# A change to a kernel

A Trainium2 kernel in raw Bass. Each change is traced through the code before it is run; then its result is given, and at the end why.

## The inputs

From the reference program:

~~~python
kernel_name = 'mk_flamingo_gated_d4_seqx_r8_027d01'
~~~

The reference program's inputs, by name, type and shape:

~~~text
x: float32 [32, 128, 128]
ctx_1024: float32 [32, 77, 128]
g_xattn: float32 [4]
g_ffn: float32 [4]
L0_xattn_Wq: float32 [128, 128]
L0_xattn_bq: float32 [128]
L0_xattn_Wk: float32 [128, 128]
L0_xattn_bk: float32 [128]
L0_xattn_Wv: float32 [128, 128]
L0_xattn_bv: float32 [128]
L0_xattn_Wo: float32 [128, 128]
L0_xattn_bo: float32 [128]
L0_ffn_router_w: float32 [8, 128]
L0_ffn_w1: float32 [8, 128, 512]
L0_ffn_w2: float32 [8, 512, 128]
L1_xattn_sim_alpha: float32 [1]
L1_xattn_sim_beta: float32 [1]
L1_ffn_router_w: float32 [8, 128]
L1_ffn_router_b: float32 [8]
L1_ffn_w1: float32 [8, 128, 512]
L1_ffn_b1: float32 [8, 512]
L1_ffn_w2: float32 [8, 512, 128]
L1_ffn_b2: float32 [8, 128]
L1_ffn_gamma: float32 [128]
L1_ffn_beta: float32 [128]
L2_xattn_Wq: float32 [128, 128]
L2_xattn_Wk: float32 [128, 128]
L2_xattn_Wv: float32 [128, 128]
L2_xattn_Wo: float32 [128, 128]
L2_ffn_m1: float32 [128, 64]
L2_ffn_m2: float32 [64, 8, 64]
L2_ffn_mb: float32 [8, 64]
L2_ffn_w1: float32 [128, 8, 64]
L2_ffn_w2: float32 [64, 8, 128]
L2_ffn_b2: float32 [128]
L3_xattn_gamma_media: float32 [128]
L3_xattn_beta_media: float32 [128]
L3_xattn_gamma_lat: float32 [128]
L3_xattn_beta_lat: float32 [128]
L3_xattn_Wq: float32 [128, 1024]
L3_xattn_bq: float32 [1024]
L3_xattn_Wkv: float32 [128, 2048]
L3_xattn_bkv: float32 [2048]
L3_xattn_Wo: float32 [1024, 128]
L3_xattn_bo: float32 [128]
L3_ffn_Wg: float32 [128, 8]
L3_ffn_Ws1: float32 [128, 256]
L3_ffn_Ws3: float32 [128, 256]
L3_ffn_Ws2: float32 [256, 128]
L3_ffn_We1: float32 [8, 128, 256]
L3_ffn_We3: float32 [8, 128, 256]
L3_ffn_We2: float32 [8, 256, 128]
~~~

## The kernel

This version passes the check below. Parts that the changes do not touch are left out, as marked.

~~~python
from contextlib import ExitStack
import concourse.bass as bass
from concourse import mybir
ALU = mybir.AluOpType
ACT = mybir.ActivationFunctionType
AX = mybir.AxisListType
F32 = mybir.dt.float32
BF16 = mybir.dt.bfloat16
F32R = mybir.dt.float32r
B = 32
S = 128
D = 128
# ... lines 13 to 20 left out
E0, F0 = 8, 512
# ... lines 22 to 29 left out
HBATCH = B // HALVES
# ... lines 31 to 94 left out
    m.earlier = sb("earlier_rows", [128, 128], BF16)
# ... lines 96 to 106 left out
    m.psum = ctx.enter_context(nc.psum_tensor("psum", [128, 8, 512], F32))
# ... lines 108 to 277 left out
def head_attention(nc, m, sem, layer, w, r, clear):
# ... lines 279 to 295 left out
    EXP = LOGITS_STEPS[-1]
    PICK, COUNT = EXP + 1, EXP + 2
    SCATTER = COUNT + 1
# ... lines 299 to 301 left out
    with ExitStack() as ctx:
# ... lines 303 to 324 left out
        with nc.Block() as block:
# ... lines 326 to 445 left out
            def _(dve):
# ... lines 447 to 453 left out
                def step(b, par, front, middle, back, tail):
# ... lines 455 to 495 left out
                    if at == PICK:
                        dve.wait_ge(s["route_exp"], 1)
                        pick_first(nc, m, r, 0, link)
                    if at == COUNT:
# ... lines 500 to 505 left out
                    if at == COUNT + 1:
                        weigh_experts(nc, m, r, 0, link)
                    if at == COUNT + 2:
                        expert_of_tiles(nc, m, r, 0, link, s["route_known"])
# ... lines 510 to 525 left out
                    if at == PICK:
                        pick_second(nc, m, r, 0, link, s["route_picked"])
                    if at == COUNT:
                        slots_of_pairs(nc, m, r, 0, link, s["route_ranked"])
# ... lines 530 to 537 left out
            def _(pe):
# ... lines 539 to 563 left out
                def step(b, par, front, middle, back, tail):
# ... lines 565 to 581 left out
                    if tail:
# ... lines 583 to 587 left out
                        if at is not None and at - 1 == COUNT:
# ... lines 589 to 617 left out
                    if tail:
# ... lines 619 to 626 left out
                        if at == COUNT:
# ... lines 628 to 876 left out
        self.before = sb("before_in_batch", [S, E0, HBATCH])
# ... lines 878 to 909 left out
    link(nc.vector.tensor_tensor(pk, p, spread(r.top[:, k, :]), ALU.is_ge))
    link(nc.vector.tensor_tensor(pk, pk, down, ALU.mult))
    link(nc.vector.tensor_reduce(r.work[:, :], pk, AX.X, ALU.max))
    link(nc.vector.tensor_tensor(pk, pk, spread(r.work[:, :]), ALU.is_equal))
    if k == 0:
        link(nc.vector.scalar_tensor_tensor(p, pk, -4.0, p, ALU.mult, ALU.add))
def pick_second(nc, m, r, half, link, picked):
    pick_one(nc, m, r, half, 1, link)
    nc.vector.tensor_tensor(r.either[:, half, :].rearrange("p (b e) -> p b e", e=E0), r.pick[:, 0, :, :], r.pick[:, 1, :, :], ALU.add).then_inc(picked, 1)
def pick_experts(nc, m, r, half, link, picked):
    pick_first(nc, m, r, half, link)
    pick_second(nc, m, r, half, link, picked)
def weigh_experts(nc, m, r, half, link):
    gate = m.gate[:, 4 + r.layer:5 + r.layer]
    link(nc.vector.scalar_tensor_tensor(r.work[:, :], r.top[:, 0, :], 1e-9 if r.layer == 0 else 0.0, r.top[:, 1, :], ALU.add, ALU.add))
    link(nc.vector.reciprocal(r.rec[:, :], r.work[:, :]))
    link(nc.vector.tensor_scalar(r.rec[:, :], r.rec[:, :], gate, 1.0 if r.layer == 0 else 1.0 / 3.0, ALU.mult, ALU.mult))
    link(nc.vector.tensor_tensor(r.weight[:, half, :, :], r.top[:, :, :], r.rec[:, :].unsqueeze(1).to_broadcast([S, 2, HBATCH]), ALU.mult))
def place_in_slots(nc, m, r, half, link, ranked):
    rank_pairs(nc, m, r, link)
    slots_of_pairs(nc, m, r, half, link, ranked)
def rank_pairs(nc, m, r, link):
    by_expert = [S, E0, HBATCH]
    link(nc.vector.tensor_tensor_scan(r.upto[:, :, :].rearrange("p e b -> p (e b)"), m.continues[:, :],
                                      r.total[:, :, :].rearrange("p e b -> p (e b)"), 0.0, ALU.mult, ALU.add))
    link(nc.vector.tensor_scalar(r.count_i[:, :], r.upto[:, :, HBATCH - 1], float(SUB - 1), None, ALU.add))
    link(nc.vector.tensor_scalar(r.count_i[:, :], r.count_i[:, :], SUB.bit_length() - 1, None, ALU.logical_shift_right))
    link(nc.vector.tensor_copy(r.count[:, :], r.count_i[:, :]))
    link(nc.vector.tensor_tensor_scan(r.last[:, :], m.ones8[:, :], r.count[:, :], 0.0, ALU.mult, ALU.add))
    link(nc.vector.tensor_tensor(r.first[:, :], r.last[:, :], r.count[:, :], ALU.subtract))
    link(nc.vector.tensor_tensor(r.upto[:, :, :], r.upto[:, :, :], r.total[:, :, :], ALU.subtract))
    link(nc.vector.scalar_tensor_tensor(r.rank[:, :, :], r.first[:, :].unsqueeze(2).to_broadcast(by_expert), float(SUB), r.upto[:, :, :],
                                        ALU.mult, ALU.add))
    link(nc.vector.tensor_tensor(r.rank[:, :, :], r.rank[:, :, :], r.before[:, :, :], ALU.add))
def slots_of_pairs(nc, m, r, half, link, ranked):
    for k in range(2):
        link(nc.vector.tensor_tensor(r.product[:, :, :], r.rank[:, :, :].rearrange("p e b -> p b e"), r.pick[:, k, :, :], ALU.mult))
        link(nc.vector.tensor_reduce(r.slot_f[:, k, :], r.product[:, :, :], AX.X, ALU.add))
    nc.vector.tensor_copy(r.slot[:, half, :, :], r.slot_f[:, :, :]).then_inc(ranked, 1)
def expert_of_tiles(nc, m, r, half, link, known):
    link(nc.vector.tensor_tensor(r.passed[:, :, :], m.tile_number[:, :].unsqueeze(2).to_broadcast([1, SUBS, E0]),
                                 r.last[0:1, :].unsqueeze(1).to_broadcast([1, SUBS, E0]), ALU.is_ge))
    link(nc.vector.tensor_reduce(r.work_row[:, :], r.passed[:, :, :], AX.X, ALU.add))
    nc.vector.tensor_scalar(r.expert[:, half, :], r.work_row[:, :], float(E0 - 1), None, ALU.min).then_inc(known, 1)
def sparse_experts(nc, m, sem, layer, r, router_t, shared_weights, clear, out=None, tail=True):
    hidden = F0 if layer == 0 else F3
    chunks = hidden // 128
    sides = 1 if layer == 0 else 2
    shared = shared_weights is not None
    down_at = sides * hidden
    names = ("parts_ready var_ready sd_ready rstd_ready shift_ready xn_ready xt_in_psum xts_ready logits_in_psum "
             "exp_wanted exp_ready picked counted counts_read ranked tiles_known scale_ready "
             "sorted_t_in_psum sorted_t_ready hidden_in_psum silu_ready hidden_ready "
             "y_in_psum y_ready y_stored_0 y_stored_1 combined link "
             "shared_loaded shared_hidden shared_silu shared_hid_ready shared_y shared_added stored")
    s = {n: sem(f"{n}_ffn{layer}") for n in names.split()}
    scattered, gathered = m.scattered[layer], m.gathered[layer]
    tile_loaded = m.tile_loaded[layer]
    y_stored = [s[f"y_stored_{k}"] for k in range(2)]
    gate = m.gate[:, 4 + layer:5 + layer]
    LOADS = 3
    NTILES = HALVES * TILES
    LAG = 4
    PLACED = 1
    FIRST_GROUP = PLACED * PGROUPS
    with ExitStack() as ctx:
        def sb(name, shape, dtype=F32):
            return ctx.enter_context(nc.sbuf_tensor(f"{name}_ffn{layer}", shape, dtype))
        xn, xts, probs, top, either, slot, weight, expert = r.xn, r.xts, r.probs, r.top, r.either, r.slot, r.weight, r.expert
        xs = sb("sorted_rows", [128, DEPTH, TILE // 128, D])
        w = r.w_up if layer == 0 else sb("tile_weights_up", [128, DEPTH, TILE // SUB, down_at])
        w_down = r.w if layer == 0 else sb("expert_weights_down", [128, E0, chunks * D])
        xst = sb("sorted_transposed", [D, 2, TILE])
        silu = sb("silu", [128, 2, TILE]) if layer == 3 else None
        hid = sb("hidden", [128, 2, chunks, TILE])
        y = sb("expert_rows", [128, 2, TILE // 128, D])
        yg = r.gathered
        if shared:
            su, sd_ = sb("shared_w_up", [D, sides, hidden]), sb("shared_w_down", [128, chunks, D])
            ssilu = sb("shared_silu", [128, 2, GT])
# ... lines 990 to 996 stand in the diff
        with nc.Block() as block:
            @block.sync
            def _(sync):
                if shared:
                    ws1, ws3, ws2 = shared_weights
                    sync.dma_start(su[:, 0, :], ws1).then_inc(s["shared_loaded"], 16)
                    sync.dma_start(su[:, 1, :], ws3).then_inc(s["shared_loaded"], 16)
                    sync.dma_start(sd_[:, :, :], ws2.rearrange("(c f) d -> f c d", f=128)).then_inc(s["shared_loaded"], 16)
                def load_weights(n):
                    k, half, j = n % DEPTH, n // TILES, n % TILES
                    if j == 0:
                        wait(sync, s["tiles_known"], half + 1 - PLACED)
                    if n >= DEPTH:
                        sync.wait_ge(s["hidden_in_psum"], 2 * (n - DEPTH + 1))
                    for u in range(TILE // SUB):
                        e = sync.value_load(expert[0:1, half, j * 2 + u:j * 2 + u + 1], min_val=0, max_val=E0 - 1)
                        sync.dma_start(w[:, k, u, :], r.packed[bass.ds(e, 1), :, 0:down_at].rearrange("o p c -> p (o c)")).then_inc(tile_loaded[k], 16)
                def load_rows(n):
                    k, half, j = n % DEPTH, n // TILES, n % TILES
                    if j == 0:
                        sync.wait_ge(scattered[half], 16 * 2 * HBATCH)
                    if n >= DEPTH:
                        sync.wait_ge(s["sorted_t_in_psum"], n - DEPTH + 1)
                    sync.dma_start(xs[:, k, :, :], m.sorted_x[half][j * TILE:(j + 1) * TILE, :].rearrange("(u p) d -> p u d", p=128))\
                        .then_inc(tile_loaded[k], 16)
                early = DEPTH if layer == 0 else 3
                if layer == 3:
                    for n in range(early):
                        load_weights(n)
                for n in range(early):
                    load_rows(n)
                if layer == 3:
                    for e in range(E0):
                        sync.dma_start(w_down[:, e, :], r.packed[e][:, down_at:]).then_inc(m.experts_loaded[layer], 16)
                for n in range(early, NTILES):
                    load_weights(n)
                    load_rows(n)
                if out is not None:
                    for g in range(NGB):
                        sync.wait_ge(s["combined"], (g + 1) * GB)
                        if shared:
                            sync.wait_ge(s["shared_added"], g + 1)
                        rows = slice(g * GB, (g + 1) * GB)
                        sync.dma_start(out[rows].rearrange("b s d -> s b d"), m.x[:, rows, :]).then_inc(s["stored"], 16)
                    sync.wait_ge(s["stored"], 16 * NGB)
            @block.gpsimd
            def _(pool):
                clear(pool)
                for half in range(PLACED, HALVES):
                    pool.wait_ge(s["ranked"], half + 1 - PLACED)
                    for b in range(HBATCH):
                        for k in range(2):
                            nc.gpsimd.indirect_dma_start(m.sorted_x[half][:, :], bass.IndirectOffsetOnAxis(slot[:, half, k, b:b + 1], 0),
                                                         xn[:, half * HBATCH + b, :], None).then_inc(scattered[half], 16)
                for half in range(HALVES):
                    done = (half + 1) * TILES
                    pool.wait_ge(y_stored[0], 16 * ((done + 1) // 2))
                    pool.wait_ge(y_stored[1], 16 * (done // 2))
                    for b in range(HBATCH if tail or half < HALVES - 1 else 0):
                        n = half * HBATCH + b
                        if n >= 4:
                            pool.wait_ge(s["combined"], n - 3)
                        for k in range(2):
                            nc.gpsimd.indirect_dma_start(yg[:, n % 4, k, :], None, m.sorted_y[half][:, :],
                                                         bass.IndirectOffsetOnAxis(slot[:, half, k, b:b + 1], 0)).then_inc(gathered[n % 4], 16)
            @block.scalar
            def _(act):
                act.wait_ge(s["var_ready"], 1)
                nc.scalar.activation(m.sd[:, :], m.var[:, :], ACT.Sqrt, bias=m.eps[:, 0:1]).then_inc(s["sd_ready"], 1)
                def copy_group(g):
                    act.wait_ge(s["xt_in_psum"], g + 1)
                    if g >= 2 and not shared:
                        act.wait_ge(s["logits_in_psum"], g - 1)
                    at = FIRST_GROUP + g if shared else g % 2
                    nc.scalar.copy(xts[:, at * GT:(at + 1) * GT], m.psum[:, 4 + (g if g < 2 else 3 - g), :]).then_inc(s["xts_ready"], 1)
                preload(nc, m, ACT.Gelu if layer == 0 else ACT.Silu)
                def keep(n):
                    act.wait_ge(s["y_ready"], n + 1)
                    act.dma_start(m.sorted_y[n // TILES][n % TILES * TILE:(n % TILES + 1) * TILE, :].rearrange("(u p) d -> p u d", p=128), y[:, n % 2, :, :])\
                        .then_inc(y_stored[n % 2], 16)
                for n in range(NTILES):
                    par = n % 2
                    if n >= 3:
                        keep(n - 3)
                    if layer == 0:
                        if n >= 2:
                            act.wait_ge(s["y_in_psum"], n - 1)
                        for half in range(2):
                            act.wait_ge(s["hidden_in_psum"], n * 2 + half + 1)
                            nc.scalar.activation(hid[:, par, 2 * half:2 * half + 2, :].rearrange("p c t -> p (c t)"), m.psum[:, 2 * par + half, :],
                                                 ACT.Gelu).then_inc(s["hidden_ready"], 1)
                    else:
                        act.wait_ge(s["hidden_in_psum"], n * 2 + 1)
                        if n >= 1:
                            act.wait_ge(s["hidden_ready"], n)
                        nc.scalar.activation(silu[:, :, :].rearrange("p c t -> p (c t)"), m.psum[:, 2 * par, :], ACT.Silu).then_inc(s["silu_ready"], 1)
                    if n == 0:
                        copy_group(0)
                        copy_group(1)
                    if n in (1, 2):
                        copy_group(n + 1)
                    if n == PICK:
                        act.wait_ge(s["exp_wanted"], 1)
                        nc.scalar.activation(probs[:, LAST, :, :], probs[:, LAST, :, :], ACT.Exp,
                                             scale=1.0 if layer == 0 else -1.0).then_inc(s["exp_ready"], 1)
                for n in range(NTILES - 3, NTILES):
                    keep(n)
                if shared:
                    for g in range(NGB):
                        for c in range(chunks):
                            act.wait_ge(s["shared_hidden"], g * chunks + c + 1)
                            if g * chunks + c >= 2:
                                act.wait_ge(s["shared_hid_ready"], g * chunks + c - 1)
                            nc.scalar.activation(ssilu[:, c, :], m.psum[:, c, :], ACT.Silu).then_inc(s["shared_silu"], 1)
                if out is None:
                    preload(nc, m, ACT.Sqrt)
            @block.vector
            def _(dve):
                count_links = [0]
                def link(ins):
                    count_links[0] += 1
                    ins.then_inc(s["link"], 1)
                    dve.wait_ge(s["link"], count_links[0])
                def normalise(g):
                    for t in range(GB):
                        at = (FIRST_GROUP + g) * GB + t
                        ins = nc.vector.tensor_scalar(xn[:, at, :], m.x[:, at, :], m.rstd[:, at:at + 1], m.shift[:, at:at + 1], ALU.mult, ALU.add)
                    ins.then_inc(s["xn_ready"], 1)
                def route_last(n):
                    p = probs[:, LAST, :, :]
                    raw = logits_at.rearrange("p (b e) -> p b e", e=E0)
                    if n == WANT:
                        dve.wait_ge(s["logits_in_psum"], PGROUPS)
                        if layer == 0:
                            link(nc.vector.tensor_reduce(top[:, 0, :], raw, AX.X, ALU.max))
                            nc.vector.tensor_tensor(p, raw, top[:, 0, :].unsqueeze(2).to_broadcast([S, HBATCH, E0]), ALU.subtract).then_inc(s["exp_wanted"], 1)
                        else:
                            nc.vector.tensor_copy(p, raw).then_inc(s["exp_wanted"], 1)
                    if n == PICK:
                        dve.wait_ge(s["exp_ready"], 1)
# ... lines 1137 to 1154 stand in the diff
                    link(nc.vector.scalar_tensor_tensor(m.x[:, n, :], yg[:, n % 4, 0, :], weight[:, half, 0, b:b + 1], m.x[:, n, :], ALU.mult, ALU.add))
                    nc.vector.scalar_tensor_tensor(m.x[:, n, :], yg[:, n % 4, 1, :], weight[:, half, 1, b:b + 1], m.x[:, n, :], ALU.mult, ALU.add)\
                        .then_inc(s["combined"], 1)
                    if out is None:
                        dve.wait_ge(s["combined"], n + 1)
                        nc.vector.bn_stats(m.moments[:, n, :], m.x[:, n, :])
                def transposed(n):
                    dve.wait_ge(s["sorted_t_in_psum"], n + 1)
                    if n >= 2:
                        dve.wait_ge(s["hidden_in_psum"], (n - 1) * 2)
                    nc.vector.tensor_copy(xst[:, n % 2, :], m.psum[:, 6 + n % 2, 0:TILE]).then_inc(s["sorted_t_ready"], 1)
                def gated(n):
                    dve.wait_ge(s["hidden_in_psum"], n * 2 + 2)
                    dve.wait_ge(s["silu_ready"], n + 1)
                    if n >= 2:
                        dve.wait_ge(s["y_in_psum"], n - 1)
                    nc.vector.tensor_tensor(hid[:, n % 2, :, :].rearrange("p c t -> p (c t)"), silu[:, :, :].rearrange("p c t -> p (c t)"),
                                            m.psum[:, 2 * (n % 2) + 1, :], ALU.mult).then_inc(s["hidden_ready"], 1)
                variance_of_x(nc, m, dve, s["parts_ready"], s["var_ready"])
                if shared:
                    nc.vector.tensor_scalar(third[:, :], gate, 1.0 / 3.0, None, ALU.mult).then_inc(s["scale_ready"], 1)
                transposed(0)
                rstd_of_x(nc, m, dve, s["sd_ready"], s["rstd_ready"], s["shift_ready"])
                normalise(0)
                normalise(1)
                if layer == 3:
                    gated(0)
                transposed(1)
                normalise(2)
                normalise(3)
                for n in range(NTILES):
                    if n + 1 < NTILES and layer == 3:
                        gated(n + 1)
                    if n + 2 < NTILES:
                        transposed(n + 2)
                    dve.wait_ge(s["y_in_psum"], n + 1)
                    if n >= 2:
                        dve.wait_ge(y_stored[n % 2], 16 * (n // 2))
                    nc.vector.tensor_copy(y[:, n % 2, :, :], m.psum[:, 4 + n % 2, 0:TILE].rearrange("p (u d) -> p u d", d=D)).then_inc(s["y_ready"], 1)
                    done, at = (n - LAG) // TILES, (n - LAG) % TILES
                    if done >= 1 and at < HBATCH:
                        combine((done - 1) * HBATCH + at)
                    route_last(n)
                if shared:
                    dve.wait_ge(s["scale_ready"], 1)
                    for g in range(NGB + 1):
                        if g < NGB:
                            for c in range(chunks):
                                dve.wait_ge(s["shared_silu"], g * chunks + c + 1)
                                if g >= 2:
                                    dve.wait_ge(s["shared_y"], g - 1)
                                nc.vector.tensor_tensor(shid[:, g % 2, c, :], ssilu[:, c, :], m.psum[:, 2 + c, :], ALU.mult).then_inc(s["shared_hid_ready"], 1)
                        if g >= 1:
                            dve.wait_ge(s["shared_y"], g)
                            dve.wait_ge(s["combined"], B - HBATCH + max(0, g - 2) * 2)
                            xg = m.x[:, (g - 1) * GB:g * GB, :].rearrange("p b d -> p (b d)")
                            nc.vector.scalar_tensor_tensor(xg, m.psum[:, 4 + (g - 1) % 2, :], third[:, 0:1], xg, ALU.mult, ALU.add).then_inc(s["shared_added"], 1)
                            if g >= 2:
                                dve.wait_ge(s["shared_added"], g)
                                combine(B - HBATCH + 2 * g - 4)
                                combine(B - HBATCH + 2 * g - 3)
                    for n in range(B - 2, B):
                        combine(n)
                elif tail:
                    for n in range(B - HBATCH, B):
                        combine(n)
            @block.tensor
            def _(pe):
                def group(g):
                    pe.wait_ge(s["xn_ready"], g + 1)
                    if g == 2:
                        pe.wait_ge(s["xts_ready"], 2)
                    if g == 3:
                        pe.wait_ge(s["xts_ready"], 1)
                        pe.wait_ge(s["y_ready"], 1)
                    for t in range(GB):
                        mm = nc.tensor.transpose(m.psum[:, 4 + (g if g < 2 else 3 - g), t * S:(t + 1) * S], xn[:, (FIRST_GROUP + g) * GB + t, :], m.ident[:, :])
                    mm.then_inc(s["xt_in_psum"], 1)
                def logits(g):
                    pe.wait_ge(s["xts_ready"], g + 1)
# ... lines 1235 to 1239 left out
                def count_picks():
                    pe.wait_ge(s["picked"], 1)
                    nc.tensor.matmul(before_at, m.earlier[:, :], either[:, LAST, :], start=True, stop=True)
                    nc.tensor.matmul(totals_at, m.all_ones[:, :], either[:, LAST, :], start=True, stop=True).then_inc(s["counted"], 1)
# ... lines 1244 to 1251 left out
                def choose(n):
                    if n == TILES:
                        pe.wait_ge(s["tiles_known"], 1)
# ... lines 1255 to 1285 left out
                for n in range(NTILES):
# ... lines 1287 to 1290 left out
                    if n == WANT + 1:
                        pe.wait_ge(s["exp_wanted"], 1)
                    if n == COUNT + 1:
# ... lines 1294 to 1299 left out
                    if n == WANT:
                        logits(3)
                    if n == COUNT:
# ... lines 1303 to 1861 left out
def latent_attention(nc, m, sem, r, clear):
# ... lines 1863 to 1872 left out
    with ExitStack() as ctx:
# ... lines 1874 to 1907 left out
        with nc.Block() as block:
# ... lines 1909 to 1996 left out
            def _(dve):
# ... lines 1998 to 2054 left out
                def full(b, par, front, middle, back):
# ... lines 2056 to 2088 left out
                    if at == RANK + 2:
                        weigh_experts(nc, m, r, 0, link)
                        expert_of_tiles(nc, m, r, 0, link, s["route_known"])
# ... lines 2092 to 2290 left out
~~~

## The check

Each version is built for the chip and then run in the instruction-level simulator with its race detector on. The run must end, and the outputs must be finite and agree with the reference within bounds. A version can fail by a data race, a semaphore race, a deadlock, NaN or inf, wrong values, a read of memory that it has not written, or a refusal by the build. The simulator fills memory that was never written with NaN and refuses most reads of bytes that still belong to an earlier tile.

## Change 1, to the kernel above

~~~diff
--- before.py
+++ after.py
@@ -990,7 +990,7 @@
             shid = sb("shared_hidden", [128, 2, chunks, GT])
             third = sb("gate_third", [S, 1])
         LAST = HALVES - 1
-        WANT, PICK, COUNT = 2, 3, 6
+        WANT, PICK, COUNT = 2, 3, 5
         logits_at = m.psum[:, 7, 256:256 + HBATCH * E0]
         before_at = m.psum[:, 7, 256:256 + HBATCH * E0]
         totals_at = m.psum[:, 7, 256 + HBATCH * E0:256 + 2 * HBATCH * E0]
@@ -1137,18 +1137,17 @@
                         pick_first(nc, m, r, LAST, link)
                     if n == PICK + 1:
                         pick_second(nc, m, r, LAST, link, s["picked"])
-                    if n == PICK + 2:
-                        weigh_experts(nc, m, r, LAST, link)
                     if n == COUNT:
                         dve.wait_ge(s["counted"], 1)
                         nc.vector.tensor_copy(r.before[:, :, :], before_at.rearrange("p (b e) -> p e b", e=E0)).then_inc(s["counts_read"], 1)
                         nc.vector.tensor_copy(r.total[:, :, :], totals_at.rearrange("p (b e) -> p e b", e=E0)).then_inc(s["counts_read"], 1)
                         dve.wait_ge(s["counts_read"], 2)
                         rank_pairs(nc, m, r, link)
+                        slots_of_pairs(nc, m, r, LAST, link, s["ranked"])
                     if n == COUNT + 1:
-                        slots_of_pairs(nc, m, r, LAST, link, s["ranked"])
+                        expert_of_tiles(nc, m, r, LAST, link, s["tiles_known"])
                     if n == COUNT + 2:
-                        expert_of_tiles(nc, m, r, LAST, link, s["tiles_known"])
+                        weigh_experts(nc, m, r, LAST, link)
                 def combine(n):
                     half, b = n // HBATCH, n % HBATCH
                     dve.wait_ge(gathered[n % 4], 32 * (n // 4 + 1))
~~~

### Trace

1. The diff, in order.
   - `WANT, PICK, COUNT = 2, 3, 5` moves every `n == COUNT` and `COUNT + 1` site in `sparse_experts` one tile earlier: `route_last` on VectorE and the count block on TensorE. It touches `before_at` and `totals_at` (PSUM bank 7, columns 256 up), `counted`, and `counts_read`.
   - `weigh_experts` leaves trip `PICK + 2` (5) for trip `COUNT + 2` (7). It touches `r.work`, `r.rec`, and `r.weight[:, LAST]`.
   - `slots_of_pairs` joins `rank_pairs` in trip 5 and touches `r.product`, `slot_f`, `slot`, and `ranked`.
   - `expert_of_tiles` goes to trip 6 and touches `r.passed`, `work_row`, `expert`, and `tiles_known`.

2. Do the VectorE data dependencies survive? Trip 3 runs `pick_first` and trip 4 runs `pick_second`, whose last add increments `picked`. Trip 5 waits `counted` 1, copies `before` and `total`, waits `counts_read` 2, then ranks. `rank_pairs` ends through `link`, so `r.rank` is finished before `slots_of_pairs` multiplies it. `r.last`, read by `expert_of_tiles`, is also written through `link`. These reads close.

3. Does moving `weigh_experts` lose an input or arrive late? It reads `r.top` and writes `r.work`, `r.rec`, and `weight`. The printed intervening code uses `rank`, `product`, `slot_f`, and `work_row`, none of which overwrites `top` by name. The first `weight[:, 1]` use is `combine` of half 1, and those calls stand after the tile loop. The in-loop call `combine((done - 1) * HBATCH + at)` serves the earlier half. Its last instruction is linked, so the value is in place in time.

4. Does `picked` deadlock? `picked` comes at the end of VectorE trip 4, after `y_in_psum` 5, hidden tile 5 in layer 3, and transposed tile 6. TensorE already waits at trip 3 (`WANT + 1`) for `exp_wanted`, made at the end of VectorE trip 2. So before that wait it must have issued y 2, hidden 3 (layer 3), and transpose 4. The same pattern shifted by two puts y 4, hidden 5, and transpose 6 before trip 5's count block. The chain runs forward.

5. Do `ranked` and `tiles_known` still match? GpSimd waits `ranked` 1; `choose` waits `tiles_known` 1 at `n == TILES`; SP waits `half + 1 - PLACED`, which is 1 for half 1. Each is incremented once, and earlier than before. No count changes.

6. Which other users has bank 7? `transposed(n)` reads `m.psum[:, 6 + n % 2, 0:TILE]`. Even tiles use bank 6 and odd tiles bank 7, on all 128 partitions. VectorE trip `n` reads tile `n + 2`. Before the change, trip 6 involves tile 8 in bank 6. After it, trip 5 involves tile 7 in bank 7. The parity flips. `WANT = 2` is even too: its logits go to bank 7 in the trip of tile 4, which is in bank 6, and the guard at `WANT + 1 = 3` stands before tile 5 in bank 7.

7. What orders `count_picks` after the read of tile 7? Its printed wait is `pe.wait_ge(s["picked"], 1)`, which covers VectorE only to the end of trip 4, whose last transposed copy is tile 6. `transposed(7)` is issued in trip 5, later. TensorE can therefore issue both count matmuls to bank 7 while VectorE copies tile 7 from its columns 0 to 255. Columns differ, but the Trainium skill's PSUM page says a TensorE write and a VectorE read in one bank and quadrant collide even at disjoint columns.

8. Was this closed before? Tile 7 was copied in VectorE trip 5, and TensorE at trip 6 would work on hidden 7, which has to consume `sorted_t_ready` 8 before the count block. At trip 5 the corresponding work is hidden 6, needing only `sorted_t_ready` 7. That placement is inferred from `gated(n + 1)` followed by `transposed(n + 2)`; the TensorE lines 1294 to 1299 are left out. An unseen wait on `sorted_t_ready` 8 there would close it.

9. Does the readout side add a fault? VectorE reads the counts in trip 5, and the TensorE guard falls at trip 6, before tile 8 in bank 6. The next bank 7 tile is 9, at trip 7, after the guard. This side closes.

10. The dependency chains, counts, and values hold, so deadlock and wrong values rank low. The open access is `count_picks` into bank 7 against `transposed(7)` reading that bank, with no printed wait between them. The forecast is a data race through a PSUM bank conflict, tempered by the omitted TensorE lines.

Verdict before the run: it fails with a data race (chance of passing: 32 in 100).

### Result

The version failed with a data race.

~~~text
PsumBankConflict: PSUM bank conflict (core 0): DVE READ(psum) and the earlier PE WRITE(psum) both use PSUM bank 7, partitions 0-31, and nothing orders them: the earlier instruction is PE instruction #1657 and engine DVE is only synchronized with PE instructions through #1655.
Prior Instruction I-6869 :  PE Matmult out=[dt.float32@psum_set+3968:[[4096, 128], [1, 128]]] in=[dt.bfloat16@picked_either_ffn0_set+128:[[256, 128], [1, 128]], dt.bfloat16@all_ones_set:[[128, 128], [1, 128]]] start_tensor_calc=True stop_tensor_calc=True tile_size=(128, 128) tile_position=(0, 0)  update:S[counted_ffn0]++1
Current Instruction I-5963 : DVE TensorCopy wait:S[hidden_in_psum_ffn0]>=12 out=[dt.float32@sorted_transposed_ffn0_set+256:[[512, 128], [1, 256]]] in=[dt.float32@psum_set+3584:[[4096, 128], [1, 256]]]  update:S[sorted_t_ready_ffn0]++1
~~~

## Trying a fix

Step 7 of the trace found it: PE #1657, I-6869, is the `totals_at` matmul of `count_picks`, and DVE I-5963 is `transposed(7)`, whose waits reach only PE #1655. `COUNT` now falls on an odd tile, so the counts need bank 6, whose tile 6 copy precedes `picked`.

~~~diff
--- before.py
+++ after.py
@@ -993,6 +993,6 @@
         WANT, PICK, COUNT = 2, 3, 5
         logits_at = m.psum[:, 7, 256:256 + HBATCH * E0]
-        before_at = m.psum[:, 7, 256:256 + HBATCH * E0]
-        totals_at = m.psum[:, 7, 256 + HBATCH * E0:256 + 2 * HBATCH * E0]
+        before_at = m.psum[:, 6, 256:256 + HBATCH * E0]
+        totals_at = m.psum[:, 6, 256 + HBATCH * E0:256 + 2 * HBATCH * E0]
         with nc.Block() as block:
             @block.sync
~~~

Bank 6 holds tile 6, copied before `picked`, and next tile 8. The guard at `COUNT + 1` likely stands before tile 8's transposes, as the `WANT + 1` guard must for tile 5. Columns 256 to 511 of bank 6 are unused in printed code. No wait or count changes, so no new deadlock is expected. The risks are a left-out use of bank 6 and an aliased buffer met by the moved routing steps. Chance of passing: 87 in 100.

The patched version passed the check.

The run confirms that the counts in bank 6 cure the fault; the patched version was not run on a chip. It adds no wait, keeps every moved step of the change, and gives up no overlap in the printed lines. What keeps tile 8's write behind the readout is a left-out guard, marked likely in the forecast; the pass agrees with it but does not show the line. No other printed place needs mending.

## Why change 1 failed

The rule that decides comes from the Trainium skill's PSUM page: TensorE writing and VectorE reading one bank and quadrant collide even at disjoint columns. A run on a chip could go wrong: where the two accesses overlap in time, the error is raised and the read mostly returns wrong data.

Before the change, the copy of the same trip was tile 8's, in bank 6. Tile 7's copy was one trip back, likely ordered by an unprinted wait on `sorted_t_ready`.

The trace in hindsight. Step 7 decided it, after step 6 found the parity flip, and both hold. The message settles step 8's doubt: no unseen wait on `sorted_t_ready` 8 orders tile 7's copy before the count matmuls. Step 8's account of the passing kernel and step 9's guard before tile 8 rest on left-out TensorE lines, as do the placement in step 4 and that of step 6's guard before tile 5. The message names one of the two count matmuls; step 7's claim for both is likely right, since both use bank 7. The patched version passed, so the check found no second fault behind the first.

To carry over. When a pipelined step moves by one trip and borrows part of a PSUM bank whose tiles alternate by parity, work out which tile another engine reads from that bank at the new trip, and find the wait that orders the two by bank and quadrant, not by columns.
